# A change to a kernel

A Trainium2 kernel in raw Bass. Each change is traced through the code before it is run; then its result is given, and at the end why.

## The inputs

From the reference program:

~~~python
kernel_name = 'mk_seq_preln_d1_jaxref_r4_5a07e1'
~~~

The reference program's inputs, by name, type and shape:

~~~text
L0_attn_x: float32 [8, 1024, 256]
L0_attn_W_q: float32 [256, 256]
L0_attn_W_k: float32 [256, 256]
L0_attn_W_v: float32 [256, 256]
L0_attn_W_o: float32 [256, 256]
L0_attn_log_c: float32 []
L0_attn_beta: float32 []
L0_attn_attention_bias: float32 []
L0_ffn_kernel: bfloat16 [256, 256]
L0_ffn_input_scale: float32 [1]
L0_ffn_kernel_scale: float32 [1]
L0_ffn_bias: bfloat16 [256]
~~~

## The kernel

This version passes the check below. Parts that the changes do not touch are left out, as marked.

~~~python
import math
from contextlib import ExitStack
import concourse.bass as bass
from concourse import mybir
ALU = mybir.AluOpType
ACT = mybir.ActivationFunctionType
AX = mybir.AxisListType
F32 = mybir.dt.float32
BF16 = mybir.dt.bfloat16
I32 = mybir.dt.int32
P = 128
ACT_SET = "natural_log_exp_and_others"
EPS = 1e-5
# ... lines 14 to 17 left out
B, S, D = 8, 1024, 256
H, DH = 16, 16
HG, HPG = 4, 4
GT = 4
GTOK = GT * P
NG = B * S // GTOK
KT = S // P
RD = 18
RU = 19
HB = 32
NS = 16
VW = DH + NS
PW = 2 * DH + NS
STEPS = HG * KT
N = NG * STEPS
UNIT = 4
RING = 4
FLT_MAX = 3.4028234e38
BOTH = 2
EARLY = 4
PROJECT_SLOTS = 35
FINISH_SLOTS = 34
PROJECT_USES = {("X", 0): (4, BOTH), ("X", 1): (5, BOTH),
                ("M", 0): (7, BOTH), ("M", 1): (8, BOTH), ("M", 2): (9, BOTH), ("M", 3): (10, BOTH),
                ("M", 4): (11, BOTH), ("M", 5): (12, BOTH), ("M", 6): (13, BOTH), ("M", 7): (15, BOTH),
# ... lines 43 to 50 stand in the diff
              ("R", 3): (20, BOTH)}
SECOND_USES = dict(PROJECT_USES)
SECOND_USES.update({("R", i): (24 + i, 0 if i in (3, 6) else BOTH) for i in range(8)})
SECOND_USES.update({("A", 0): (27, 1), ("A", 1): (30, 1)})
FIRST_FILLS = ([("X", 0, 0, 6), ("X", 0, 1, 7)] + [("M", 0, i, (2, 3, 4, 5, 6, 7, 2, 3)[i]) for i in range(8)]
               + [("X", 1, 0, 4), ("X", 1, 1, 5)] + [("M", 1, i, (6, 7, 2, 3, 4, 5, 6, 7)[i]) for i in range(8)]
               + [("R", 0, 4, 4), ("R", 0, 0, 5)]
               + [("R", 0, i, bank) for i, bank in ((5, 6), (1, 7), (6, 6), (2, 7), (7, 6), (3, 7))])
FIRST_PLACE = {(kind, n, i): j for j, (kind, n, i, bank) in enumerate(FIRST_FILLS)}
class Shared:
    pass
class Steps:
    def __init__(self, eng, sem, start):
        self.eng, self.sem, self.start, self.n = eng, sem, start, 0
    def __call__(self, ins):
        ins.then_inc(self.sem, 1)
        self.n += 1
        self.eng.wait_ge(self.sem, self.start + self.n)
    def mark(self, ins):
        ins.then_inc(self.sem, 1)
        self.n += 1
    def settle(self):
        self.eng.wait_ge(self.sem, self.start + self.n)
# ... lines 74 to 80 left out
def _sb(nc, ctx, name, shape, dt=F32):
    return ctx.enter_context(nc.sbuf_tensor(name, shape, dt))
def _sem(nc, ctx, name):
    return ctx.enter_context(nc.semaphore(name))
def setup_stage(nc, ctx, g, scratch, kraw, kval, ktmp, ktmp2):
# ... lines 86 to 90 left out
    w_in, s_in, k_in = (_sem(nc, ctx, n) for n in ("w_in", "s_in", "k_in"))
    consts, wt_ps, sc_ps, wt_done = (_sem(nc, ctx, n) for n in ("consts", "wt_ps", "sc_ps", "wt_done"))
    v_steps, to_act, to_dve, g_steps, const_rdy = (
        _sem(nc, ctx, n) for n in ("v_steps", "to_act", "to_dve", "g_steps", "const_rdy"))
    own = {}
    def sync(sp):
        for k, w in enumerate((g.W_q, g.W_k, g.W_v, g.W_o)):
            sp.dma_start(wraw[:, k], w.rearrange("(c p) d -> p c d", p=P)).then_inc(w_in, 16)
        for k, a in enumerate((g.log_c, g.beta, g.attention_bias, g.input_scale, g.kernel_scale)):
            sp.dma_start(srow[0:1, k:k + 1], a.rearrange("(a n) -> a n", a=1)).then_inc(s_in, 16)
        sp.dma_start(brow, g.ffn_bias.rearrange("(a n) -> a n", a=1)).then_inc(s_in, 16)
# ... lines 102 to 104 left out
        step = Steps(pool, g_steps, 0)
# ... lines 106 to 117 left out
    def tensor(pe):
        pe.wait_ge(consts, 4)
        pe.wait_ge(w_in, 16 * 4)
        for k in range(4):
            for oc in range(2):
                for dc in range(2):
                    ins = pe.transpose(g.ps[:, 2 + k, dc * D + oc * P:dc * D + oc * P + P],
# ... lines 125 to 147 left out
    def vector(v):
        step = Steps(v, v_steps, 0)
        v.wait_ge(sc_ps, 2)
        step(v.tensor_copy(t[:, 0:5], g.ps[:, 0, 0:5]))
        step.mark(v.tensor_copy(g.bias_b[:, :], g.ps[:, 1, 0:D]))
        step(v.tensor_scalar(t[:, 20:22], t[:, 0:2], -1.0, None, ALU.mult))
        v.tensor_tensor(t[:, 6:8], t[:, 0:2], t[:, 20:22], ALU.min).then_inc(to_act, 1)
        step(v.tensor_scalar(t[:, 22:24], t[:, 0:2], 0.0, None, ALU.max))
        v.wait_ge(to_dve, 2)
        v.tensor_tensor(g.sc[:, 0:2], t[:, 22:24], t[:, 10:12], ALU.add).then_inc(to_act, 1)
        v.wait_ge(to_act, 2)
        v.wait_ge(to_dve, 4)
        step(v.reciprocal(t[:, 24:25], t[:, 13:14]))
        step(v.tensor_scalar(t[:, 25:26], t[:, 24:25], g.C_SP, t[:, 13:14], ALU.mult, ALU.add))
        step(v.tensor_scalar(g.SQC, t[:, 25:26], 0.5, None, ALU.mult))
        step(v.reciprocal(g.ISQC, g.SQC))
        step(v.tensor_scalar(g.NEGB, g.C_BP, g.ISQC, -1.0, ALU.mult, ALU.mult))
        step(v.tensor_scalar(g.M2SC, g.SQC, -2.0, None, ALU.mult))
        step(v.tensor_scalar(t[:, 19:20], t[:, 2:3], -1.0, None, ALU.mult))
        step(v.tensor_tensor(t[:, 18:19], t[:, 19:20], t[:, 19:20], ALU.subtract))
        step(v.tensor_scalar(t[:, 14:15], g.ISQC, -EPS, None, ALU.add))
        v.tensor_scalar(t[:, 15:16], t[:, 14:15], g.SQC, None, ALU.mult).then_inc(to_act, 1)
        v.wait_ge(to_dve, 7)
        step(v.tensor_tensor(t[:, 26:27], t[:, 16:17], t[:, 17:18], ALU.subtract))
        step(v.tensor_scalar(g.ZS, t[:, 26:27], g.ISQC, 0.5, ALU.mult, ALU.mult))
        step(v.reciprocal(g.INV_SIN, t[:, 3:4]))
        step(v.reciprocal(g.INV_SK, t[:, 4:5]))
        step(v.tensor_scalar(g.S_OUT, t[:, 3:4], t[:, 4:5], None, ALU.mult))
        v.sem_inc(const_rdy, 1)
        own["v"] = step.n
    def vector_kernel(v):
        step = Steps(v, v_steps, own["v"])
# ... lines 180 to 196 left out
def root_guess(v, step, x, y):
    step(v.tensor_scalar(y.bitcast(I32), x.bitcast(I32), -0.5, SEED, ALU.mult, ALU.add))
def newton(v, step, x, y, t, times):
    for _ in range(times):
        step(v.tensor_tensor(t, y, y, ALU.mult))
        step(v.scalar_tensor_tensor(t, t, -0.5, x, ALU.mult, ALU.mult))
        step(v.scalar_tensor_tensor(y, t, 1.5, y, ALU.add, ALU.mult))
# ... lines 204 to 206 left out
    def add(self, key):
        self.place[key] = len(self.place)
# ... lines 209 to 212 left out
def at(table, slot, half):
    return [key for key, where in table.items() if where == (slot, half) or (half, where) == (1, (slot, BOTH))]
def begun(table, slot):
    return [key for key, where in table.items() if where == (slot, BOTH)]
def halves(part, items):
    items = list(items)
    return items if part is None else items[:len(items) // 2] if part == 0 else items[len(items) // 2:]
def project_stage(nc, ctx, g, a, uses):
    def sb(name, shape, dt=F32):
        return _sb(nc, ctx, name, shape, dt)
    xt = sb("xt", [P, GT, D])
    stats, mv = sb("stats", [P, GT, 6]), sb("mv", [P, GT, 2])
    veps, rstd, rtmp = (sb(n, [P, GT]) for n in ("veps", "rstd", "rtmp"))
# ... lines 226 to 228 left out
    ss, y, y2 = (sb(n, [P, GT, 3 * H]) for n in ("ss", "y", "y2"))
# ... lines 230 to 239 left out
    (x1_in, p_filled, p_copied, a_filled, squared, reduced, p_steps, zeroed) = (
        _sem(nc, ctx, "pr_" + n) for n in (
            "x1_in", "p_filled", "p_copied", "a_filled", "squared", "reduced", "p_steps", "zeroed"))
# ... lines 243 to 249 left out
    OWN = {0: 9, 1: 10, 9: 2, 11: 2, 13: 2, 16: 3, 17: 4, 18: 6, 19: 2, 20: 6, 21: 5, 22: 4}
    PER = sum(OWN.values())
    def pool_zero(pool, setup):
        step = Steps(pool, zeroed, 0)
# ... lines 254 to 264 left out
    def sync(sp, n, k):
        if k == 6 and n + 1 < NG:
            sp.wait_ge(a.b7_filled, uses.after(("X", n, 1)))
            sp.dma_start(xt[:, :, :], g.x_g[n + 1]).then_inc(x_in, 16)
        if k == 34:
            b, u = n // 2, n % 2
            toks = slice(u * GTOK, (u + 1) * GTOK)
            kts = slice(u * GT, (u + 1) * GT)
            if n == 0:
                sp.wait_ge(p_copied, len(FIRST_FILLS))
            else:
                sp.wait_ge(a.b7_copied, uses.after(("R", n, 3 if n == 1 else 7)))
            sp.dma_start(g.q_d[b, :, :, toks], a.q_T[:, n % 3]).then_inc(a.stored, 16)
            sp.dma_start(g.k_d[b, :, :, toks], a.k_T[:, b % 2, :, toks]).then_inc(a.stored, 16)
            sp.wait_ge(v_rdy, 2 * n + 2)
            sp.dma_start(g.v_d[b, :, kts, :], a.vals[:, b % 2, kts].rearrange("p k c r -> p k (c r)")).then_inc(
                a.stored, 16)
            sp.wait_ge(rows_rdy, 2 * n + 2)
            sp.dma_start(g.rk_d[b, :, :, kts], a.rk[:, b % 2, :, kts]).then_inc(a.stored, 16)
    def first_sync(sp, which):
# ... lines 285 to 288 left out
        else:
            sp.wait_ge(p_filled, FIRST_PLACE["X", 0, 1] + 1)
            sp.dma_start(xt[:, :, :], g.x_g[2]).then_inc(x_in, 16)
    def fill(pe, n, key, bank, part=None):
        kind, i = key
        if kind == "X":
            for t in halves(part, range(GT)):
                ins = pe.transpose(bank[:, t * P:(t + 1) * P], x_of(n)[:, t, i * P:(i + 1) * P], g.ident[:, :])
        elif kind == "M":
            t, half = i // 2, i % 2
            for dc in halves(part, range(2)):
                ins = pe.matmul(bank[:, 0:384], xnT[:, dc, t * P:(t + 1) * P],
                                g.wT[:, dc, half * 384:(half + 1) * 384], start=dc == 0, stop=dc == 1)
        elif kind == "R":
            qk, hg = i // HG, i % HG
            for t in halves(part, range(GT)):
                ins = pe.transpose(bank[:, t * P:(t + 1) * P],
                                   rows[:, qk, t, hg * HPG:(hg + 1) * HPG, :].rearrange("p h r -> p (h r)"),
                                   g.ident[:, :])
        elif i == 0:
            pe.wait_ge(amax_rdy, n + 1)
            ins = pe.transpose(bank[0:2 * H, 0:P], amax[:, :], g.ident[:, :])
        else:
            pe.wait_ge(amax_r_rdy, n + 1)
            ins = pe.transpose(bank[0:1, 0:2 * H], amax_r[:, :], g.ident[0:2 * H, 0:2 * H])
        return ins
    def tensor(pe, n, key, part=None):
        kind, i = key
        if part != 1:
            if uses.before((kind, n, i)):
                pe.wait_ge(a.b7_copied, uses.before((kind, n, i)))
            else:
                pe.wait_ge(p_copied, len(FIRST_FILLS))
            if kind == "X" and i == 0:
                pe.wait_ge(xn_rdy, n + 1)
            if kind == "R" and i % HG == 0:
                pe.wait_ge(rows_rdy, 2 * n + 2 - i // HG)
        ins = fill(pe, n, key, g.ps[:, 7, :], part)
        if part != 0:
            ins.then_inc(a.b7_filled, 1)
    def first_tensor(pe, j):
        kind, n, i, bank = FIRST_FILLS[j]
        emptied = [k + 1 for k in range(j) if FIRST_FILLS[k][3] == bank]
        if kind == "M":
            emptied.append(FIRST_PLACE["X", n, 1] + 1)
        if emptied:
            pe.wait_ge(p_copied, max(emptied))
        if kind == "X":
            pe.wait_ge(xn_rdy, n + 1)
        if kind == "R":
# ... lines 339 to 345 stand in the diff
    def first_scalar(act, j):
        kind, n, i, bank = FIRST_FILLS[j]
        src = g.ps[:, bank, :]
        act.wait_ge(p_filled, j + 1)
        if kind == "X":
            act.activation(xnT[:, i, :], src, ACT.Copy).then_inc(p_copied, 1)
        elif kind == "M":
            t, half = i // 2, i % 2
            act.activation(qkv_of(n)[:, t, 24 * half:24 * (half + 1), :].rearrange("p h d -> p (h d)"),
                           src[:, 0:384], ACT.Copy).then_inc(p_copied, 1)
            if half == 1:
                act.wait_ge(p_copied, j + 1)
# ... lines 358 to 360 left out
        else:
            qk, hg = i // HG, i % HG
            dst = a.k_T[:, 0, hg, 0:GTOK] if qk else a.q_T[:, 0, hg, :]
            act.activation(dst, src, ACT.Copy).then_inc(p_copied, 1)
    def copy(v, n, key):
        kind, i = key
        b, u = n // 2, n % 2
        if n:
# ... lines 369 to 375 stand in the diff
        elif kind == "M":
            t, half = i // 2, i % 2
            v.tensor_copy(qkv[:, t, 24 * half:24 * (half + 1), :].rearrange("p h d -> p (h d)"),
                          bank[:, 0:384]).then_inc(a.b7_copied, 1)
        elif kind == "R":
            qk, hg = i // HG, i % HG
            if i == 0 and n >= 3:
                v.wait_ge(a.pv_done, STEPS * (n - 2))
                v.wait_ge(a.stored, 64 * n)
            if qk == 0:
                v.tensor_copy(a.q_T[:, n % 3, hg, :], bank).then_inc(a.b7_copied, 1)
            else:
                v.tensor_copy(a.k_T[:, b % 2, hg, u * GTOK:(u + 1) * GTOK], bank).then_inc(a.b7_copied, 1)
        elif i == 0:
            v.tensor_reduce(amax_r[:, :], bank[0:2 * H, 0:P], AX.X, ALU.max).then_inc(amax_r_rdy, 1)
# ... lines 391 to 412 left out
    def scalar(act, n, k):
        if k == 20:
            act.wait_ge(n_rdy, n + 1)
            act.activation(e[:, :, :], nrm[:, :, :], ACT.Exp, scale=g.M2SC).then_inc(e_rdy, 1)
    def first_vector(v, n, step):
        for t in range(GT):
            v.wait_ge(squared, GT * n + t + 1)
            v.tensor_reduce(ss[:, t, :], squares(t).rearrange("p (h d) -> p h d", d=DH), AX.X, ALU.add).then_inc(
# ... lines 421 to 434 left out
    def vector(v, n, k, first=None):
        b, u = n // 2, n % 2
        step = first or Steps(v, d_steps, PER * (n - 2) + sum(count for slot, count in OWN.items() if slot < k))
        xt, qkv = x_of(n), qkv_of(n)
# ... lines 439 to 454 left out
        if k == 2:
            for t in range(GT):
                ins = v.tensor_scalar(xt[:, t, :], xt[:, t, :], mv[:, t, 0:1], rstd[:, t:t + 1],
# ... lines 458 to 498 left out
        if k == 22:
            if n >= 4:
                v.wait_ge(a.stored, 64 * n)
# ... lines 502 to 505 left out
            v.tensor_reduce(amax[:, :], a4[:, :, :].rearrange("p t h -> p h t"), AX.X, ALU.max).then_inc(amax_rdy, 1)
# ... lines 507 to 513 left out
    p.pool_zero, p.sync, p.tensor, p.copy, p.scalar, p.vector = pool_zero, sync, tensor, copy, scalar, vector
    p.first_sync, p.first_tensor, p.first_largest, p.await_largest = first_sync, first_tensor, first_largest, await_largest
    p.first_scalar, p.first_vector, p.p_steps = first_scalar, first_vector, p_steps
    p.v_rdy, p.p_copied = v_rdy, p_copied
    return p
def finish_stage(nc, ctx, g, prefix, on, b7_filled, b7_copied, uses):
    def sb(name, shape, dt=F32):
        return _sb(nc, ctx, prefix + name, shape, dt)
    xt = sb("xt", [P, GT, D])
    sq = sb("osq", [P, GT, H, DH])
    ss, y, y2 = (sb("o" + n, [P, GT, H]) for n in ("ss", "y", "y2"))
    ocT = sb("ocT", [P, 2, GTOK])
    x1 = sb("x1", [P, GT, D])
    stats, mv = sb("stats", [P, GT, 6]), sb("mv", [P, GT, 2])
    veps, rstd, rtmp, rmax = (sb(n, [P, GT]) for n in ("veps", "rstd", "rtmp", "rmax"))
    xb, xq = sb("xb", [P, GT, D], BF16), sb("xq", [P, GT, D], BF16)
    scaled = sq
    xqT, yb = xb[:, :, :].rearrange("p t d -> p (t d)").rearrange("p (c n) -> p c n", c=2), xq
    vf, sp1, sp2 = xt[:, :, :].rearrange("p t d -> p (t d)"), sq[:, :, :, :].rearrange("p t h d -> p (t h d)"), \
        ocT[:, :, :].rearrange("p c n -> p (c n)")
    (f_in, oc_rdy, xq_rdy, yb_rdy, res_rdy, res_out, steps_v) = (_sem(nc, ctx, prefix + n) for n in (
        "in", "oc", "xq", "yb", "res", "out", "steps_v"))
    psb = g.ps[:, 7, :].bitcast(BF16)
    OWN = {3: 1, 4: 2, 6: 11, 20: 9, 21: 10, 22: 4, 23: 2, 24: 2, 27: 2, 32: 1}
    PER = sum(OWN.values())
# ... lines 539 to 545 stand in the diff
            sp.dma_start(g.out_g[n], x1[:, :, :]).then_inc(res_out, 16)
    def tensor(pe, n, key, part=None):
        kind, i = key
        bank = g.ps[:, 7, :]
        if part != 1:
            if uses.before((kind, n, i)):
                pe.wait_ge(b7_copied, uses.before((kind, n, i)))
            if kind == "T" and i == 0:
                pe.wait_ge(oc_rdy, n + 1)
            if kind == "Q":
                pe.wait_ge(xq_rdy, n + 1)
        if kind == "T":
            for t in halves(part, range(GT)):
                ins = pe.transpose(bank[:, t * P:(t + 1) * P],
                                   scaled[:, t, i * 8:(i + 1) * 8, :].rearrange("p h d -> p (h d)"), g.ident[:, :])
        elif kind == "W":
            for a in halves(part, range(2)):
                t = 2 * i + a
                for dc in range(2):
                    ins = pe.matmul(bank[:, a * D:(a + 1) * D], ocT[:, dc, t * P:(t + 1) * P],
                                    g.woT[:, dc, :], start=dc == 0, stop=dc == 1)
        elif kind == "Q":
            for dc in halves(part, range(2)):
                for t in range(GT):
                    ins = pe.transpose(psb[:, dc * GTOK + t * P:dc * GTOK + (t + 1) * P],
                                       xq[:, t, dc * P:(dc + 1) * P], g.ident_b[:, :])
        else:
            for a in halves(part, range(2)):
                t = 2 * i + a
                for dc in range(2):
                    ins = pe.matmul(bank[:, a * D:(a + 1) * D], xqT[:, dc, t * P:(t + 1) * P],
                                    g.kq[:, dc, :], start=dc == 0, stop=dc == 1)
        if part != 0:
            ins.then_inc(b7_filled, 1)
    def copy(v, n, key):
        kind, i = key
        bank = g.ps[:, 7, :]
        v.wait_ge(b7_filled, uses.after((kind, n, i)))
        two = slice(2 * i, 2 * i + 2)
        if kind == "T":
            v.tensor_copy(ocT[:, i, :], bank).then_inc(b7_copied, 1)
        elif kind == "W":
            if i == 0:
                v.wait_ge(f_in, 16 * (n + 1))
                if n >= 1:
                    v.wait_ge(res_out, 16 * n)
            v.tensor_tensor(x1[:, two, :].rearrange("p t d -> p (t d)"),
                            xt[:, two, :].rearrange("p t d -> p (t d)"), bank, ALU.add).then_inc(b7_copied, 1)
        elif kind == "Q":
            v.tensor_copy(xqT[:, :, :], psb.rearrange("p (c n) -> p c n", c=2)).then_inc(b7_copied, 1)
        else:
            v.tensor_scalar(yb[:, two, :].rearrange("p t d -> p (t d)"), bank, g.S_OUT, None,
                            ALU.mult).then_inc(b7_copied, 1)
    def vector(v, n, k, on_rdy=None):
        step = Steps(v, steps_v, PER * n + sum(count for slot, count in OWN.items() if slot < k))
# ... lines 601 to 616 left out
        if k == 20:
            v.wait_ge(b7_copied, uses.after(("W", n, 1)))
# ... lines 619 to 639 left out
        if k == 25:
            v.tensor_tensor(xq[:, :, :].rearrange("p t d -> p (t d)"), sp2, sp1, ALU.subtract).then_inc(xq_rdy, 1)
        if k == 27:
            step(v.tensor_reduce(rmax[:, :], xt[:, :, :], AX.X, ALU.max, apply_absolute_value=True))
            step(v.tensor_scalar(rmax[:, :], rmax[:, :], FLT_MAX / 464.001, 0.0, ALU.mult, ALU.mult))
        if k == 32:
            v.wait_ge(b7_copied, uses.after(("Y", n, 1)))
            step(v.tensor_tensor(yb[:, :, :], yb[:, :, :], g.bias_b[:, :].unsqueeze(1).broadcast_to([P, GT, D]),
                                 ALU.add))
            for t in range(GT):
                ins = v.scalar_tensor_tensor(x1[:, t, :], yb[:, t, :], rmax[:, t:t + 1], x1[:, t, :],
# ... lines 651 to 658 stand in the diff
    with ExitStack() as ctx:
        def sb(name, shape, dt=F32):
            return _sb(nc, ctx, name, shape, dt)
        a = Shared()
        a.q_T = sb("q_T", [P, 3, HG, GTOK])
        a.k_T = sb("k_T", [P, 2, HG, S])
        a.vals = sb("vals", [P, 2, KT, H // 2, PW])
# ... lines 666 to 668 left out
        U = sb("U", [P, RING, HPG, GTOK])
        OTs = sb("OTs", [P, GTOK])
        den = sb("den", [P, GT * HPG])
        on = sb("on", [P, GT, H, DH])
        cm = sb("cm", [P, NG * HG])
        past, red, ones_c = sb("past", [P, 1]), sb("red", [P, 2]), sb("ones_c", [P, 1])
        names = ("d_rdy", "freed", "exp_done", "pv_done", "ot_done", "on_done", "open_rdy", "b7_filled",
                 "b7_copied", "stored", "m_rdy", "past_rdy", "sum_steps", "max_steps",
                 "flag_ps", "ln_open", "rqb_in")
        (d_rdy, freed, exp_done, a.pv_done, ot_done, on_done, a.open_rdy, a.b7_filled, a.b7_copied,
         a.stored, m_rdy, past_rdy, sum_steps, max_steps, flag_ps, ln_open, rqb_in) = (
# ... lines 680 to 692 stand in the diff
            return found
        def projected(G, s):
            slots = [(2, k) for k in ([], [], [0, 1], [2, 3])[s]] if G == 0 and s < 4 else [(2, STEPS * G + s)]
            slots += [(n, STEPS * (G + 2 - n) + s + EARLY) for n in range(3, NG)]
            return [(n, k) for n, k in slots if 0 <= k < PROJECT_SLOTS]
# ... lines 698 to 704 stand in the diff
            first_use[n] = len(uses.place)
# ... lines 706 to 718 stand in the diff
        flat = finish.sq[:, :, :, :].rearrange("p t h d -> p (t h d)")
        setup = setup_stage(nc, ctx, g, U[:, 0:2].rearrange("p r h q -> p (r h q)"), finish.xb[:, 0:2, :],
                            flat[:, 0:2 * D], flat[:, 2 * D:], finish.ocT[:, 0, :])
        KERNEL_STEP = 12
        def split(n):
            return n // STEPS, (n % STEPS) // KT, n % KT
        def banks(n):
# ... lines 726 to 736 left out
        with nc.Block() as block:
            @block.sync
            def _(sp):
                def load_rq(x):
                    G, hg = x // HG, x % HG
                    b, u = G // 2, G % 2
                    if hg == 0:
                        sp.wait_ge(a.stored, 64 * (G + 1))
# ... lines 745 to 748 left out
                    sp.dma_start(rqb[:, :, :], rq.unsqueeze(0).broadcast_to([P, HPG, GTOK])).then_inc(rqb_in, 16)
# ... lines 750 to 752 left out
                setup.sync_kernel(sp)
                project.first_sync(sp, 2)
                project.sync(sp, 0, 34)
                load_rq(0)
                for n in range(N):
                    G, s = n // STEPS, n % STEPS
                    if n % KT == UNIT and n + KT < N:
# ... lines 760 to 773 stand in the diff
                project.pool_zero(pool, setup)
            @block.tensor
            def _(pe):
                def turned(n, i):
                    if n == 0:
                        pe.wait_ge(project.p_copied, FIRST_PLACE["R", n, i] + 1)
                    else:
                        pe.wait_ge(a.b7_copied, uses.after(("R", n, i)))
                def distances(n, second):
# ... lines 783 to 789 left out
                    if second and n >= 1:
                        pe.wait_ge(freed, n)
                    if not second and n >= 2:
                        pe.wait_ge(freed, n - 1)
                    for i in range(2):
                        h = 2 * second + i
                        ins = pe.matmul(g.ps[:, 2 * pair + i, :], a.k_T[HB * h:HB * h + RD, b % 2, hg, kt * P:(kt + 1) * P],
                                        a.q_T[HB * h:HB * h + RD, G % 3, hg, :], start=True, stop=True)
                    if second:
                        ins.then_inc(d_rdy, 1)
                def values(n):
                    G, hg, kt = split(n)
                    b = G // 2
                    pe.wait_ge(exp_done, n + 1)
                    pe.wait_ge(project.v_rdy, 2 * (2 * b + kt // 4 + 1))
                    if n == 0:
                        pe.wait_ge(project.p_copied, FIRST_PLACE["R", 0, 7] + 1)
                    if kt == 0 and n >= KT:
                        pe.wait_ge(ot_done, n // KT)
                    for h in range(HPG):
                        ins = pe.matmul(g.ps[HB * h:HB * h + VW, 6, :], a.vals[:, b % 2, kt, (hg * HPG + h) // 2, DH * (h % 2):DH * (h % 2) + VW],
                                        U[:, n % RING, place(n, h), :], start=kt == 0, stop=kt == KT - 1)
                    ins.then_inc(pv_done, 1)
                def turn_sums(G, hg):
                    x = HG * G + hg
                    pe.wait_ge(a.b7_copied, uses.before(("S", G, hg)))
                    pe.wait_ge(ot_done, x + 1)
                    for t in range(GT):
                        ins = pe.transpose(g.ps[:, 7, t * P:(t + 1) * P], OTs[:, t * P:(t + 1) * P], g.ident[:, :])
                    ins.then_inc(a.b7_filled, 1)
                def use(kind, n, i, part=None):
                    if kind == "S":
                        turn_sums(n, i)
                    elif (kind, i) in FINISH_USES:
                        finish.tensor(pe, n, (kind, i), part)
                    else:
                        project.tensor(pe, n, (kind, i), part)
                def keep_busy(used):
                    pe.wait_ge(a.b7_copied, used)
                    pe.matmul(g.ps[:, 7, 0:D], g.ident[:, :], g.woT[:, 0, :], start=True, stop=True)
                setup.tensor(pe)
                for j, (kind, n, i, bank) in enumerate(FIRST_FILLS):
                    if (kind, n, i) == ("M", 0, 0):
                        setup.await_weights(pe)
                    if (kind, n, i) == ("R", 0, 4):
                        project.first_largest(pe, 0)
# ... lines 836 to 845 stand in the diff
                        distances(n + 1, 1)
# ... lines 847 to 853 stand in the diff
                        use(*key)
                    if n == 2:
                        distances(n + 2, 0)
                    for key in both:
                        use(*key, 0)
                    unused = n > 2 and not in_step(G, s, 0) + in_step(G, s, 1)
                    if unused:
                        keep_busy(first_use[n])
                    if n >= 1:
                        values(n - 1)
                    for key in in_step(G, s, 1):
                        use(*key, 1 if key in both else None)
# ... lines 866 to 873 stand in the diff
            @block.scalar
            def _(act):
                act.preload_act_table_set(ACT_SET)
                exponent = act.alloc_register("exponent")
                def first_copies(kinds, n, numbers):
                    for j, (kind, m, i, bank) in enumerate(FIRST_FILLS):
                        if kind in kinds and m == n and i in numbers:
# ... lines 881 to 883 left out
                def log(n, is_open):
                    if is_open:
                        act.wait_ge(freed, n + 1)
                        act.activation(U[:, n % RING], U[:, n % RING], ACT.Ln, scale=-2.0, bias=1.0).then_inc(ln_open, 1)
                    else:
# ... lines 889 to 891 left out
                        act.activation(U[:, n % RING].rearrange("p b n -> p (b n)"), chunk(n), ACT.Ln,
                                       scale=-2.0 / EPS, bias=1.0).then_inc(freed, 1)
                def power(n, *logs):
                    for done in logs:
                        act.wait_ge(done, n + 1)
                    act.activation(U[:, n % RING], U[:, n % RING], ACT.Exp, scale=exponent).then_inc(exp_done, 1)
                def unit(n0, is_open):
# ... lines 899 to 902 left out
                        project.scalar(act, 1, 20)
                    for n in range(n0, n0 + UNIT):
                        G, s = n // STEPS, n % STEPS
                        if is_open and n > n0:
                            power(n - 1, ln_open)
                        log(n, is_open)
                        if not is_open and n > n0:
# ... lines 910 to 916 stand in the diff
                                power(n0 - 1, freed, ln_open)
                            act.sem_inc(ln_open, UNIT)
                        for m, k in projected(G, s):
                            project.scalar(act, m, k)
                setup.scalar_weights(act)
                first_copies("X", 0, range(2))
# ... lines 923 to 929 left out
                act.activation(past[:, :], g.NEGB, ACT.Exp, scale=math.log(2.0 * U_EXACT + 1.0)).then_inc(past_rdy, 1)
                act.reg_load(exponent, g.NEGB[0:1, :].bitcast(I32))
                first_copies("R", 0, (4, 0))
                for n0 in range(0, N, UNIT):
                    o = opened(n0)
                    act.wait_ge(a.open_rdy, flags_of(n0))
                    hold(act, passed_act)
                    is_open = act.value_load(a.opens[0:1, o:o + 1], min_val=0, max_val=1)
                    with act.If(is_open > 0):
                        unit(n0, True)
# ... lines 940 to 945 stand in the diff
                first.mark(v.memset(ones_c[:, :], 1.0))
                def bound(n):
                    G, hg, kt = split(n)
                    if n >= RING:
                        v.wait_ge(pv_done, n - RING + 1)
                    for h in range(HPG):
                        ins = v.tensor_scalar(U[:, n % RING, place(n, h), :], rqb[:, h, :],
                                              a.rk[:, (G // 2) % 2, hg * HPG + h, kt:kt + 1],
                                              1.0 / EPS, ALU.mult, ALU.min)
                    ins.then_inc(m_rdy, 1)
                def clamp(n):
# ... lines 957 to 959 left out
                    v.tensor_tensor(all4, all4, chunk(n), ALU.mult).then_inc(freed, 1)
                def copy_sums(x):
                    v.wait_ge(pv_done, KT * (x + 1))
                    if x >= 1:
                        v.wait_ge(a.b7_filled, uses.after(("S", (x - 1) // HG, (x - 1) % HG)))
                    v.tensor_copy(OTs[:, :], g.ps[:, 6, :]).then_inc(ot_done, 1)
                def normalise(G, hg):
# ... lines 967 to 970 left out
                    v.wait_ge(a.b7_filled, uses.after(("S", G, hg)))
# ... lines 972 to 974 left out
                    for odd in range(2):
                        v.tensor_tensor(on[:, :, hg * HPG + odd:(hg + 1) * HPG:2, :],
                                        pairs[:, :, odd * (2 * VW - DH):odd * (2 * VW - DH) + DH].rearrange(
                                            "p (t c) r -> p t c r", t=GT),
                                        den[:, odd::2].rearrange("p (t c) -> p t c", t=GT).unsqueeze(3).broadcast_to(
                                            [P, GT, HPG // 2, DH]), ALU.mult).then_inc(on_done, 1)
                    v.wait_ge(on_done, 2 * x + 2)
                    v.sem_inc(a.b7_copied, 1)
                def copy(kind, n, i):
                    if kind == "S":
                        normalise(n, i)
                    elif (kind, i) in FINISH_USES:
                        finish.copy(v, n, (kind, i))
                    else:
                        project.copy(v, n, (kind, i))
                def unit(n0, is_open):
                    for n in range(n0, n0 + UNIT):
# ... lines 992 to 996 left out
                            copy(*key)
                        for key in in_step(G, s, 1):
                            copy(*key)
                        if n % KT == 0 and n >= KT:
                            copy_sums(n // KT - 1)
                        for m, k in finished(G, s):
# ... lines 1003 to 1008 stand in the diff
                    project.vector(v, 0, k, first)
                setup.vector(v)
                for k in range(3):
                    project.vector(v, 1, k, first)
                project.first_vector(v, 0, first)
                for i in range(2):
                    project.copy(v, 0, ("A", i))
                project.first_vector(v, 1, first)
                for n0 in range(0, N, UNIT):
# ... lines 1018 to 1020 left out
                    is_open = v.value_load(a.opens[0:1, o:o + 1], min_val=0, max_val=1)
                    with v.If(is_open > 0):
                        v.wait_ge(rqb_in, 16 * (n0 // KT + 1))
                        bound(n0)
                        clamp(n0)
                        unit(n0, True)
                    with v.Else():
                        v.sem_inc(m_rdy, UNIT)
# ... lines 1029 to 1039 stand in the diff
                v.wait_ge(max_steps, 2)
                v.tensor_scalar(red[:, 0:1], red[:, 0:1], past[:, :], None, ALU.is_gt).then_inc(max_steps, 1)
                v.wait_ge(max_steps, 3)
                v.tensor_tensor(red[:, 0:1], red[:, 0:1], red[:, 1:2], ALU.add).then_inc(max_steps, 1)
                v.wait_ge(flag_ps, 1)
                v.tensor_copy(g.flag[:, :], g.ps[0:1, 7, 0:1]).then_inc(max_steps, 1)
def emit_general(nc, g):
    with ExitStack() as ctx:
# ... lines 1048 to 1053 left out
        X, Z, T = sb("X", [P, S]), sb("Z", [P, S]), sb("T", [P, S])
        WT = sb("WT", [P, KT, P])
        Og, rsum = sb("Og", [P, DH]), sb("rsum", [P, 1])
        gin, p_rdy, v_rdy, a_rdy, gout = (_sem(nc, ctx, "ge_" + n) for n in ("in", "p_rdy", "v_rdy", "a_rdy", "out"))
        passed_sp = _sem(nc, ctx, "ge_passed_sp")
        gv, ga, ga_ones = (_sem(nc, ctx, "ge_" + n) for n in ("v_steps", "a_steps", "ones"))
        GIN = 16 * 4
        def steps(eng, body, stored=None):
            needed = eng.value_load(g.flag[0:1, 0:1], min_val=0, max_val=2 * P)
            with eng.If(needed > 0):
# ... lines 1064 to 1069 left out
                if stored is not None:
                    eng.wait_ge(stored, 16 * (B * H * KT + 1))
        with nc.Block() as block:
            @block.sync
            def _(sp):
# ... lines 1075 to 1092 left out
            def _(pe):
                def body(b, hg, c, odd, t, n):
# ... lines 1095 to 1104 left out
                    for k in range(KT):
                        ins = pe.transpose(g.ps[:, 5 + k // 4, (k % 4) * P:(k % 4 + 1) * P], Z[:, k * P:(k + 1) * P],
# ... lines 1107 to 1109 left out
                    for k in range(KT):
                        ins = pe.matmul(g.ps[:, 7, 0:DH + 1], WT[:, k, :], Vs[:, k, :], start=k == 0, stop=k == KT - 1)
# ... lines 1112 to 1114 left out
            def _(act):
# ... lines 1116 to 1167 left out
        on = _sb(nc, ctx, "rf_on", [P, GT, H, DH])
        uses = Uses()
# ... lines 1170 to 1174 left out
        finish = finish_stage(nc, ctx, g, "rf_", on, b7_filled, b7_copied, uses)
# ... lines 1176 to 1210 left out
def layer_kernel(nc, x, W_q, W_k, W_v, W_o, log_c, beta, attention_bias, ffn_w, input_scale, kernel_scale,
# ... lines 1212 to 1217 left out
    g.out_g = out.rearrange("b (u t p) d -> (b u) p t d", t=GT, p=P)
# ... lines 1219 to 1223 left out
    with ExitStack() as root:
        def sb(name, shape, dt=F32):
            return root.enter_context(nc.sbuf_tensor(name, shape, dt))
        g.ident = sb("ident", [P, P])
        g.ident_b = sb("ident_b", [P, P], BF16)
        g.sel = sb("sel", [P, P])
        g.wT = sb("wT", [P, 2, 3 * D])
        g.woT = sb("woT", [P, 2, D])
        g.kq = sb("kq", [P, 2, D], BF16)
        g.bias_b = sb("bias_b", [P, D], BF16)
        g.flag = sb("flag", [1, 1], I32)
        g.ps = root.enter_context(nc.psum_tensor("ps", [P, 8, 512], F32))
        g.sc = sb("sc", [P, 16])
        (g.C_SP, g.C_BP, g.SQC, g.ISQC, g.NEGB, g.ZS, g.M2SC, g.EAB, g.INV_SIN, g.INV_SK, g.S_OUT) = (
            g.sc[:, k:k + 1] for k in range(11))
# ... lines 1239 to 1260 left out
~~~

## The check

Each version is built for the chip and then run in the instruction-level simulator with its race detector on. The run must end, and the outputs must be finite and agree with the reference within bounds. A version can fail by a data race, a semaphore race, a deadlock, NaN or inf, wrong values, a read of memory that it has not written, or a refusal by the build. The simulator fills memory that was never written with NaN and refuses most reads of bytes that still belong to an earlier tile.

## Change 1, to the kernel above

~~~diff
--- before.py
+++ after.py
@@ -43,8 +43,11 @@
                 ("R", 0): (25, BOTH), ("R", 1): (26, BOTH), ("R", 2): (27, 0), ("A", 0): (27, 1),
                 ("R", 3): (28, BOTH), ("R", 4): (29, BOTH), ("R", 5): (31, 0), ("A", 1): (31, 1),
                 ("R", 6): (32, BOTH), ("R", 7): (33, BOTH)}
+TOLD = 12
 FINISH_USES = {("T", 0): (12, BOTH), ("T", 1): (13, BOTH), ("W", 0): (14, BOTH), ("W", 1): (15, BOTH),
                ("Q", 0): (30, BOTH), ("Y", 0): (31, 0), ("Y", 1): (31, 1)}
+SHORT_USES = dict(FINISH_USES)
+SHORT_USES.update({("Q", 0): (27, BOTH), ("Y", 0): (28, 0), ("Y", 1): (28, 1)})
 SUM_STEPS = 10
 FIRST_USES = {("R", 4): (2, 0), ("A", 0): (2, 0), ("A", 1): (2, 1), ("R", 5): (3, BOTH), ("R", 6): (6, BOTH),
               ("R", 7): (14, BOTH), ("R", 0): (16, BOTH), ("R", 1): (17, BOTH), ("R", 2): (19, BOTH),
@@ -339,7 +342,9 @@
             pe.wait_ge(rows_rdy, 2 * n + 2 - i // HG)
         fill(pe, n, (kind, i), g.ps[:, bank, :]).then_inc(p_filled, 1)
     def first_largest(pe, i):
-        fill(pe, 0, ("A", i), g.ps[:, i, :]).then_inc(a_filled, 1)
+        if i == 0:
+            pe.wait_ge(p_copied, FIRST_PLACE["M", 1, 7] + 1)
+        fill(pe, 0, ("A", i), g.ps[:, 6 + i, :]).then_inc(a_filled, 1)
     def await_largest(pe):
         pe.wait_ge(amax_r_rdy, 1)
         pe.wait_ge(o_steps, 1)
@@ -369,7 +374,7 @@
             bank = g.ps[:, 7, :]
             v.wait_ge(a.b7_filled, uses.after((kind, n, i)))
         else:
-            bank = g.ps[:, i, :]
+            bank = g.ps[:, 6 + i, :]
             v.wait_ge(a_filled, i + 1)
         if kind == "X":
             v.tensor_copy(xnT[:, i, :], bank).then_inc(a.b7_copied, 1)
@@ -539,7 +544,7 @@
     def sync(sp, n, k):
         if k == 2:
             if n >= 1:
-                sp.wait_ge(res_rdy, n)
+                sp.wait_ge(steps_v, PER * (n - 1) + sum(count for slot, count in OWN.items() if slot <= 27))
             sp.dma_start(xt[:, :, :], g.x_g[n]).then_inc(f_in, 16)
         if k == 33:
             sp.wait_ge(res_rdy, n + 1)
@@ -651,8 +656,126 @@
                                              ALU.add, ALU.add)
             ins.then_inc(res_rdy, 1)
         assert step.n == OWN.get(k, 0), (k, step.n)
+    (l_steps, l_scaled, l_filled, l_act, l_vec) = (
+        _sem(nc, ctx, prefix + "last_" + n) for n in ("steps", "scaled", "filled", "act", "vec"))
+    LAST_OWN = {27: 1, 28: 2, 29: 7, 30: 4}
+    LAST = NG - 1
+    def last_early(v, k):
+        step = Steps(v, l_steps, sum(count for slot, count in LAST_OWN.items() if slot < k))
+        last_heads(v, step, slice(0, TOLD), [k])
+        assert step.n == LAST_OWN.get(k, 0), (k, step.n)
+    def last_heads(v, step, hs, pieces):
+        count = hs.stop - hs.start
+        if 27 in pieces:
+            step(v.tensor_tensor(sq[:, :, hs, :], on[:, :, hs, :], on[:, :, hs, :], ALU.mult))
+        if 28 in pieces:
+            step(v.tensor_reduce(ss[:, :, hs], sq[:, :, hs, :], AX.X, ALU.add))
+            step(v.tensor_scalar(ss[:, :, hs], ss[:, :, hs], EPS * EPS, None, ALU.max))
+        if 29 in pieces:
+            root_guess(v, step, ss[:, :, hs], y[:, :, hs])
+            newton(v, step, ss[:, :, hs], y[:, :, hs], y2[:, :, hs], 2)
+        if 30 in pieces:
+            newton(v, step, ss[:, :, hs], y[:, :, hs], y2[:, :, hs], 1)
+            step(v.tensor_scalar(y[:, :, hs], y[:, :, hs], g.ZS, 1.0, ALU.mult, ALU.min))
+        if 31 in pieces:
+            v.tensor_tensor(scaled[:, :, hs, :], on[:, :, hs, :],
+                            y[:, :, hs].unsqueeze(3).broadcast_to([P, GT, count, DH]), ALU.mult).then_inc(l_scaled, 1)
+    def last_sync(sp):
+        for half in range(2):
+            two = slice(2 * half, 2 * half + 2)
+            sp.wait_ge(res_rdy, LAST + half + 1)
+            sp.dma_start(g.out_g[LAST][:, two, :], x1[:, two, :]).then_inc(res_out, 16)
+        sp.wait_ge(res_out, 16 * (NG + 1))
+    def last_tensor(pe, keep_busy):
+        def turn(i, banks):
+            for t in range(GT):
+                ins = pe.transpose(g.ps[:, banks[t // 2], t * P:(t + 1) * P],
+                                   scaled[:, t, i * 8:(i + 1) * 8, :].rearrange("p h d -> p (h d)"), g.ident[:, :])
+            ins.then_inc(l_filled, 1)
+        pe.wait_ge(l_scaled, 1)
+        turn(0, (0, 0))
+        keep_busy(5, 8)
+        pe.wait_ge(l_scaled, 2)
+        turn(1, (1, 7))
+        pe.wait_ge(l_vec, 1)
+        for t in range(GT):
+            pe.wait_ge(l_act, 1 + t // 2)
+            for dc in range(2):
+                ins = pe.matmul(g.ps[:, 2 + t, 0:D], ocT[:, dc, t * P:(t + 1) * P], g.woT[:, dc, :],
+                                start=dc == 0, stop=dc == 1)
+            ins.then_inc(l_filled, 1)
+        pe.wait_ge(l_act, 2)
+        keep_busy(1, 24)
+        pe.wait_ge(xq_rdy, NG)
+        for dc in range(2):
+            turned = g.ps[:, 6 + dc, :].bitcast(BF16)
+            for t in range(GT):
+                ins = pe.transpose(turned[:, t * P:(t + 1) * P],
+                                   xq[:, t, dc * P:(dc + 1) * P], g.ident_b[:, :])
+        ins.then_inc(l_filled, 1)
+        pe.wait_ge(l_vec, 2)
+        pe.wait_ge(l_act, 3)
+        for t in range(GT):
+            for dc in range(2):
+                ins = pe.matmul(g.ps[:, t // 2, (t % 2) * D:(t % 2 + 1) * D], xqT[:, dc, t * P:(t + 1) * P],
+                                g.kq[:, dc, :], start=dc == 0, stop=dc == 1)
+            if t % 2 == 1:
+                ins.then_inc(l_filled, 1)
+    def last_scalar(act):
+        act.wait_ge(l_filled, 1)
+        act.activation(ocT[:, 0, :], g.ps[:, 0, :], ACT.Copy).then_inc(l_act, 1)
+        act.wait_ge(l_filled, 2)
+        act.activation(ocT[:, 1, 2 * P:], g.ps[:, 7, 2 * P:], ACT.Copy).then_inc(l_act, 1)
+        act.wait_ge(l_filled, 7)
+        act.activation(xqT[:, 1, :], g.ps[:, 7, :].bitcast(BF16)[:, 0:GTOK], ACT.Copy).then_inc(l_act, 1)
+        for half in range(2):
+            act.wait_ge(l_filled, 8 + half)
+            act.activation(yb[:, 2 * half:2 * half + 2, :].rearrange("p t d -> p (t d)"), g.ps[:, half, :], ACT.Copy,
+                           scale=g.S_OUT).then_inc(l_act, 1)
+    def last_vector(v):
+        step = Steps(v, l_steps, sum(LAST_OWN.values()))
+        last_heads(v, step, slice(TOLD, H), range(27, 32))
+        v.wait_ge(l_filled, 2)
+        v.tensor_copy(ocT[:, 1, 0:2 * P], g.ps[:, 1, 0:2 * P]).then_inc(l_vec, 1)
+        v.wait_ge(f_in, 16 * NG)
+        v.wait_ge(res_out, 16 * LAST)
+        for t in range(GT):
+            v.wait_ge(l_filled, 3 + t)
+            step(v.tensor_tensor(x1[:, t, :], xt[:, t, :], g.ps[:, 2 + t, 0:D], ALU.add))
+            step.mark(v.bn_stats(stats[:, t, :], x1[:, t, :]))
+        step.settle()
+        for t in range(GT):
+            step.mark(v.bn_aggr(mv[:, t, :], stats[:, t, :]))
+        step.settle()
+        step(v.tensor_scalar(veps[:, :], mv[:, :, 1], EPS, None, ALU.add))
+        root_guess(v, step, veps[:, :], rstd[:, :])
+        newton(v, step, veps[:, :], rstd[:, :], rtmp[:, :], 3)
+        for t in range(GT):
+            step.mark(v.tensor_scalar(xb[:, t, :], x1[:, t, :], mv[:, t, 0:1], rstd[:, t:t + 1],
+                                      ALU.subtract, ALU.mult))
+        step.settle()
+        step(v.tensor_scalar(vf, xb[:, :, :].rearrange("p t d -> p (t d)"), g.INV_SIN, None, ALU.mult))
+        step(v.tensor_scalar(sp1.bitcast(I32), vf.bitcast(I32), 0x7F800000, None, ALU.bitwise_and))
+        step(v.tensor_scalar(sp1, sp1, 2.0 ** -6, 1.5 * 2.0 ** 20, ALU.max, ALU.mult))
+        step(v.tensor_tensor(sp2, vf, sp1, ALU.add))
+        v.tensor_tensor(xq[:, :, :].rearrange("p t d -> p (t d)"), sp2, sp1, ALU.subtract).then_inc(xq_rdy, 1)
+        step(v.tensor_reduce(rmax[:, :], xt[:, :, :], AX.X, ALU.max, apply_absolute_value=True))
+        step(v.tensor_scalar(rmax[:, :], rmax[:, :], FLT_MAX / 464.001, 0.0, ALU.mult, ALU.mult))
+        v.wait_ge(l_filled, 7)
+        v.tensor_copy(xqT[:, 0, :], g.ps[:, 6, :].bitcast(BF16)[:, 0:GTOK]).then_inc(l_vec, 1)
+        for half in range(2):
+            two = slice(2 * half, 2 * half + 2)
+            v.wait_ge(l_act, 4 + half)
+            step(v.tensor_tensor(yb[:, two, :], yb[:, two, :], g.bias_b[:, :].unsqueeze(1).broadcast_to([P, 2, D]),
+                                 ALU.add))
+            for t in range(2 * half, 2 * half + 2):
+                ins = v.scalar_tensor_tensor(x1[:, t, :], yb[:, t, :], rmax[:, t:t + 1], x1[:, t, :],
+                                             ALU.add, ALU.add)
+            ins.then_inc(res_rdy, 1)
     p = Shared()
     p.sync, p.tensor, p.copy, p.vector, p.stored, p.oc_rdy = sync, tensor, copy, vector, res_out, oc_rdy
+    p.last_early, p.last_sync, p.last_tensor = last_early, last_sync, last_tensor
+    p.last_scalar, p.last_vector = last_scalar, last_vector
     p.xt, p.xb, p.sq, p.ocT = xt, xb, sq, ocT
     return p
 def emit_layer(nc, g):
@@ -680,13 +803,14 @@
             _sem(nc, ctx, "at_" + n) for n in names)
         passed_v, passed_act = (_sem(nc, ctx, "at_passed_" + n) for n in ("v", "act"))
         pv_done = a.pv_done
+        LAST = NG - 1
         def in_step(G, s, half):
             found = []
             if s % KT == SUM_STEPS % KT and half == 0:
                 x = HG * G + (s - SUM_STEPS) // KT
                 if 0 <= x < NG * HG and G < NG:
                     found.append(("S", x // HG, x % HG))
-            found += [(kind, n, i) for n, k in finished(G, s) for kind, i in at(FINISH_USES, k, half)]
+            found += [(kind, n, i) for n, k in finished(G, s) for kind, i in at(finish_uses(n), k, half)]
             found += [(kind, n, i) for n, k in projected(G, s) for kind, i in at(project_uses(n), k, half)]
             if G == 0:
                 found += [(kind, 1, i) for kind, i in at(FIRST_USES, s, half)]
@@ -698,7 +822,11 @@
         def project_uses(n):
             return SECOND_USES if n == 2 else PROJECT_USES
         def finished(G, s):
-            return [(n, k) for n, k in ((G - 2, s + STEPS), (G - 1, s)) if n >= 0 and 0 <= k < FINISH_SLOTS]
+            slots = [(n, STEPS * (G - 1 - n) + s) for n in range(LAST - 1)]
+            slots += [(LAST - 1, k) for k in {29: (29, 32), 30: (30, 33)}.get(s, (s,)) if G == LAST]
+            return [(n, k) for n, k in slots if 0 <= k < FINISH_SLOTS]
+        def finish_uses(n):
+            return SHORT_USES if n == LAST - 1 else FINISH_USES
         uses = Uses()
         first_use = {}
         for n in range(N):
@@ -706,13 +834,7 @@
             for half in range(2):
                 for key in in_step(n // STEPS, n % STEPS, half):
                     uses.add(key)
-        LAST = NG - 1
-        after = [(n, k) for s in range(FINISH_SLOTS) for n, k in ((LAST - 1, s + STEPS), (LAST, s))
-                 if k < FINISH_SLOTS]
-        tail = [(kind, n, i) for n, k in after for half in range(2) for kind, i in at(FINISH_USES, k, half)]
-        tail.insert(0, ("S", LAST, HG - 1))
-        for key in tail:
-            uses.add(key)
+        uses.add(("S", LAST, HG - 1))
         project = project_stage(nc, ctx, g, a, uses)
         finish = finish_stage(nc, ctx, g, "fi_", on, a.b7_filled, a.b7_copied, uses)
         a.x1 = finish.xt
@@ -760,14 +882,14 @@
                         load_rq(n // KT + 1)
                     if n == 21:
                         project.sync(sp, 1, 34)
+                    if n == N - 3:
+                        finish.sync(sp, LAST, 2)
                     for m, k in finished(G, s):
                         finish.sync(sp, m, k)
                     for m, k in projected(G, s):
                         project.sync(sp, m, k)
-                for m, k in after:
-                    finish.sync(sp, m, k)
+                finish.last_sync(sp)
                 sp.wait_ge(a.stored, 64 * NG)
-                sp.wait_ge(finish.stored, 16 * NG)
             @block.gpsimd
             def _(pool):
                 setup.pool_first(pool)
@@ -836,10 +958,10 @@
                     project.first_tensor(pe, j)
                     if (kind, n, i) == ("R", 0, 0):
                         project.first_largest(pe, 1)
-                        project.await_largest(pe)
                         distances(0, 0)
                         distances(0, 1)
                         distances(1, 0)
+                        project.await_largest(pe)
                 for n in range(N):
                     G, s = n // STEPS, n % STEPS
                     if n + 1 < N:
@@ -847,7 +969,7 @@
                     if n != 2:
                         distances(n + 2, 0)
                     both = [(kind, m, i) for m, k in projected(G, s) for kind, i in begun(project_uses(m), k)]
-                    both += [(kind, m, i) for m, k in finished(G, s) for kind, i in begun(FINISH_USES, k)]
+                    both += [(kind, m, i) for m, k in finished(G, s) for kind, i in begun(finish_uses(m), k)]
                     if G == 0:
                         both += [(kind, 1, i) for kind, i in begun(FIRST_USES, s)]
                     for key in in_step(G, s, 0):
@@ -866,8 +988,12 @@
                     if unused:
                         keep_busy(first_use[n])
                 values(N - 1)
-                for key in tail:
-                    use(*key)
+                use("S", LAST, HG - 1)
+                def keep_busy_again(bank, times):
+                    for _ in range(times):
+                        pe.matmul(g.ps[:, bank, 0:D], g.ident[:, :], g.woT[:, 0, :], start=True, stop=True)
+                pe.wait_ge(freed, N)
+                finish.last_tensor(pe, keep_busy_again)
                 pe.wait_ge(max_steps, 4)
                 pe.wait_ge(a.b7_copied, len(uses.place))
                 pe.matmul(g.ps[0:1, 7, 0:1], red[:, 0:1], ones_c[:, :], start=True, stop=True).then_inc(flag_ps, 1)
@@ -910,7 +1036,6 @@
                             power(n - 1, freed)
                         if not is_open and n == 0:
                             other_copies()
-                        if not is_open and n == 1:
                             project.scalar(act, 1, 20)
                         if not is_open and n == n0:
                             if n0:
@@ -940,6 +1065,7 @@
                     with act.Else():
                         unit(n0, False)
                 power(N - 1, freed, ln_open)
+                finish.last_scalar(act)
             @block.vector
             def _(v):
                 first = Steps(v, project.p_steps, 0)
@@ -1003,6 +1129,8 @@
                             finish.vector(v, m, k)
                         for m, k in projected(G, s):
                             project.vector(v, m, k)
+                        if G == LAST:
+                            finish.last_early(v, s)
                         if n == KERNEL_STEP:
                             setup.vector_kernel(v)
                 for k in range(3):
@@ -1029,11 +1157,7 @@
                         unit(n0, False)
                 copy_sums(NG * HG - 1)
                 normalise(LAST, HG - 1)
-                for m, k in after:
-                    for half in range(2):
-                        for kind, i in at(FINISH_USES, k, half):
-                            copy(kind, m, i)
-                    finish.vector(v, m, k)
+                finish.last_vector(v)
                 v.wait_ge(past_rdy, 1)
                 v.tensor_scalar(red[:, 1:2], g.NEGB, -EXPONENT_MAX / THETA_MAX, None, ALU.is_lt).then_inc(max_steps, 1)
                 v.tensor_reduce(red[:, 0:1], cm[:, :], AX.X, ALU.max).then_inc(max_steps, 1)
~~~

### Trace

1. Hunks in order.
- `TOLD = 12`, `SHORT_USES`: Q at slot 27 and Y at 28, instead of 30 and 31.
- `first_largest` and `copy`: the two largest-value transposes move from banks 0, 1 to banks 6, 7, with a wait on `p_copied`.
- `finish.sync`, k == 2: waits on `steps_v` instead of `res_rdy`.
- New `last_early`, `last_heads`, `last_sync`, `last_tensor`, `last_scalar`, `last_vector`, with five semaphores.
- `finished`, `finish_uses`: slot 32 of group 14 goes to s=29, slot 33 to s=30. The tail table shrinks to `("S", LAST, 3)`.
- Sync: load of group 15 at N-3, then `last_sync`.
- PE: `await_largest` after three `distances`; new tail.
- ACT: `project.scalar(act, 1, 20)` at n=0 in the closed branch; `last_scalar`.
- DVE: `last_early` in group 15, `last_vector` at the end.

2. Does the new A0 fill overwrite bank 6 or 7? FIRST_FILLS has 2+8+2+8 = 20 entries before R. M 1 6 uses bank 6 and M 1 7 bank 7. `FIRST_PLACE["M", 1, 7] + 1` = 20, so ACT has read both. A1 follows A0 on PE, so its bank is empty too. R 0 5 reuses bank 6 and R 0 1 bank 7; both come after `await_largest`, still inside the (R,0,0) iteration. `amax_r_rdy` is attached to the bank 6 read. `o_steps` was the old guard of the A1 read; the line attaching it is left out, but its role is unchanged.

3. Can the 20 be reached? DVE runs `first_vector(v, 0)`, copies A0 and A1, then `first_vector(v, 1)`. A0 needs PE, and PE now needs ACT through M 1 7. ACT writes `squares(t)` after each odd M half. If those squares had fewer than three places, ACT could wait for `reduced` of group 1, which DVE gives only after A0: a cycle. The definition of `squares` and lines 358 to 360 are left out. With one place per t, only group 0 reductions are needed, and those come first. The printed lines show no cycle; this stays the least certain place.

4. `distances(0,0)`, `(0,1)`, `(1,0)` before `await_largest`: A no longer sits in banks 0, 1, so no reader is there. Setup's reads of banks 0, 1 by DVE precede the row work that PE waits for through R and `p_copied`. R 0 4 and R 0 0 are copied by ACT with no need of the removed ordering.

5. ACT, closed branch, n=0: `project.scalar(act, 1, 20)` waits `n_rdy >= 2`. In the open branch the same call already stands before `log(0)`, so a later producer would block there too. DVE runs `first_vector(v, 1)` before its loop; the exact increment is left out.

6. `finish.sync` for n waits for slots through 27 of n-1. Slot 23 writes `vf` in `xt`; slot 27 reads it last through `step`. Slot 32 uses `yb`, `rmax`, `x1`, `bias_b` only. No reader of `xt` remains, so the load is safe. For n=15 at N-3 (s=29), slot 27 of group 14 ran at s=27: no cycle. `f_in` reaches 16*16.

7. Schedule of group 14 in G=15: k=s, with s=29 giving 29 and 32, s=30 giving 30 and 33. Groups up to 13 use 32*(G-1-n)+s, so group 13 does 32, 33 at s=0, 1. Q at 27 needs `xq_rdy` 15 from slot 25, Y at 28 follows, slot 32 waits after Y 1. S falls at 2, 10, 18, 26, so `uses` stays consistent on PE and DVE, both of which call `finish_uses`. Q's copy into `xb` comes after `vf` was made.

8. `last_early`: at 27 it writes `sq` heads 0..11, which is also `sp1`. The slot 25 subtract reads `sp1`; the Q copy at 27 waits `b7_filled`, which waits `xq_rdy`, so that read is over. `on` heads 0..11 are complete after S 2 at s=26 with `on_done`. Step counts: 1, 2, 1+6=7, 3+1=4, total 14. s=31 runs piece 31 with count 0 in `l_steps` and raises `l_scaled` to 1.

9. PE tail: `freed >= N` empties banks 0..5. turn 0 goes to bank 0, busy work to bank 5. turn 1 waits `l_scaled` 2, which DVE gives after `normalise(LAST, 3)`, so bank 7 is read out. t=0,1 land in bank 1 columns 0..255 (read by DVE), t=2,3 in bank 7 columns 256..511 (read by ACT): different banks, no collision. DVE squaring heads 12..15 while PE reads heads 0..7 is byte-disjoint.

10. `l_filled`: 1, 2, then 3..6 for banks 2..5, 7 for the Q transposes, 8, 9 for banks 0, 1. ocT parts: `l_act` 1 and `l_vec` 1 cover t=0,1; `l_act` 2 covers t=2,3. Busy work in bank 1 follows `l_vec` 1. Q transposes use bank 6 (`ot_done` waited in `turn_sums`) and bank 7 (`l_act` 2). Reads of 6 and 7 are `l_vec` 2 and `l_act` 3, both waited before the final matmuls. Bank 7's flag matmul comes later still.

11. Aliases in the tail: `sp2` is ocT, written after `l_filled` 6, so PE's W reads are done. `sp1` is written after `l_filled` 2. `yb` is `xq`; ACT writes it after `l_filled` 8, when the transposes have finished, since matmuls complete in program order. `xqT` is `xb`, read into `vf` through `step` before `xq_rdy` 16. DVE adds the bias after `l_act` 4, 5. Both copies fill all of xqT: index 0 by DVE, index 1 by ACT.

12. `x1`: DVE waits `res_out` 16*15; group 14's store is issued at s=30. `res_rdy` goes 15, 16, 17; `last_sync` waits 16 and 17, and the final `res_out` is 16*17 = 272 = 16*(NG+1). `bn_stats` follows each awaited add; `bn_aggr` follows settle.

13. ACT Copy with `scale=g.S_OUT`: the Trainium skill's ScalarE pages allow a per-partition scale pointer and PSUM input with any table. Output is bf16 in SBUF, legal. Every added DVE operation has at most one PSUM input.

14. The `rf_` stage inherits the new `sync`; its calls are left out. The five semaphores are few against the 256 on the core, of which some are reserved.

15. Forecast: the printed waits close each reuse, and a pass is expected. The riskiest new access is the A0 fill of bank 6, closed by the `p_copied` wait for 20; the residual risk is a cycle through the unseen `squares` ring.

Verdict before the run: it passes the check (chance of passing: 77 in 100).

### Result

The version passed the check.

## Why change 1 passed

A near version failed with a data race:

~~~text
PsumBankConflict: PSUM bank conflict (core 0): Activation READ(ps) and the earlier DVE READ(ps) both use PSUM bank 1, partitions 0-31, and nothing orders them: the earlier instruction is DVE instruction #2779 and engine Activation is only synchronized with DVE instructions through #2778.
Prior Instruction I-33904 : DVE TensorCopy wait:S[fi_last_filled]>=2 out=[dt.float32@fi_ocT_set+512:[[1024, 128], [1, 256]]] in=[dt.float32@ps_set+512:[[4096, 128], [1, 256]]]  update:S[fi_last_vec]++1
[cut]
~~~

From that version to this one:

~~~diff
--- before.py
+++ after.py
@@ -688,14 +688,14 @@
         sp.wait_ge(res_out, 16 * (NG + 1))
     def last_tensor(pe, keep_busy):
-        def turn(i, bank):
+        def turn(i, banks):
             for t in range(GT):
-                ins = pe.transpose(g.ps[:, bank, t * P:(t + 1) * P],
+                ins = pe.transpose(g.ps[:, banks[t // 2], t * P:(t + 1) * P],
                                    scaled[:, t, i * 8:(i + 1) * 8, :].rearrange("p h d -> p (h d)"), g.ident[:, :])
             ins.then_inc(l_filled, 1)
         pe.wait_ge(l_scaled, 1)
-        turn(0, 0)
+        turn(0, (0, 0))
         keep_busy(5, 8)
         pe.wait_ge(l_scaled, 2)
-        turn(1, 1)
+        turn(1, (1, 7))
         pe.wait_ge(l_vec, 1)
         for t in range(GT):
@@ -708,8 +708,8 @@
         keep_busy(1, 24)
         pe.wait_ge(xq_rdy, NG)
-        turned = g.ps[:, 6, :].bitcast(BF16)
         for dc in range(2):
+            turned = g.ps[:, 6 + dc, :].bitcast(BF16)
             for t in range(GT):
-                ins = pe.transpose(turned[:, dc * GTOK + t * P:dc * GTOK + (t + 1) * P],
+                ins = pe.transpose(turned[:, t * P:(t + 1) * P],
                                    xq[:, t, dc * P:(dc + 1) * P], g.ident_b[:, :])
         ins.then_inc(l_filled, 1)
@@ -726,7 +726,7 @@
         act.activation(ocT[:, 0, :], g.ps[:, 0, :], ACT.Copy).then_inc(l_act, 1)
         act.wait_ge(l_filled, 2)
-        act.activation(ocT[:, 1, 2 * P:], g.ps[:, 1, 2 * P:], ACT.Copy).then_inc(l_act, 1)
+        act.activation(ocT[:, 1, 2 * P:], g.ps[:, 7, 2 * P:], ACT.Copy).then_inc(l_act, 1)
         act.wait_ge(l_filled, 7)
-        act.activation(xqT[:, 1, :], g.ps[:, 6, :].bitcast(BF16)[:, GTOK:], ACT.Copy).then_inc(l_act, 1)
+        act.activation(xqT[:, 1, :], g.ps[:, 7, :].bitcast(BF16)[:, 0:GTOK], ACT.Copy).then_inc(l_act, 1)
         for half in range(2):
             act.wait_ge(l_filled, 8 + half)
~~~

The easiest place to break is the last group's split of two PSUM evacuations (the second `ocT` half and `xqT`) between DVE and ACT. Both engines are released by `l_filled` 2: DVE copies `g.ps[:, 1, 0:2 * P]`, ACT copies `g.ps[:, 7, 2 * P:]`. No wait orders the two, and none is needed, because `turn(1, (1, 7))` with `banks[t // 2]` puts t=0,1 in bank 1 and t=2,3 in bank 7.

In the near version `turn(1, 1)` put all four in bank 1, and ACT read `g.ps[:, 1, 2 * P:]`. The message names the bank, DVE's TensorCopy waiting `fi_last_filled` >= 2 and an unordered Activation read. The columns were disjoint; that did not help.

The rule is in the PSUM skill page as well as the message: two engines may not access one bank and quadrant at once, reads against reads included.

The same pattern followed at `l_filled` 7, where both halves of `xqT` came from bank 6; it would likely have been reported next (not run alone). `g.ps[:, 6 + dc, :]` now separates them. Refilling bank 7 there is safe after `pe.wait_ge(l_act, 2)`, and the final matmuls into banks 0 and 1 wait for `l_vec` 2 and `l_act` 3.

On a chip. No chip run of this version is shown, and a pass in the simulator leaves that open.

The trace in hindsight. The forecast was right. Step 9 decided it: bank 1 read by DVE, bank 7 by ACT, "different banks, no collision"; step 10 did the same for banks 6 and 7. Recounted: 20 fills before the first R, 14 early steps, `l_filled` to 9, `res_out` 272.

Step 3 rested on the left-out `squares` definition and ACT lines, step 5 on the left-out `n_rdy` increment, step 2 partly on the unseen `o_steps` increment, step 6 on left-out slot 23, step 14 on unseen calls. The pass settles the doubt of a start-up cycle in steps 3 and 5 for the simulator, without showing how many places `squares` has.

To carry over. When a change splits one PSUM tile's evacuation between ScalarE and VectorE under the same semaphore value, check that the halves lie in different banks (or quadrants); disjoint columns of one bank still conflict, even for two reads.
